# A change to a kernel

A Trainium2 kernel in Tile for eight cores. Each change is traced through the code before it is run; then its result is given, and at the end why.

## The inputs

From the reference program:

~~~python
kernel_name = 'mk_seq_preln_d1_jaxref_r8_5037b3'
~~~

The reference program's inputs, by name, type and shape, before any split over the cores:

~~~text
L0_attn_x: bfloat16 [8, 512, 128]
L0_attn_norm_w: bfloat16 [128]
L0_attn_Wq: bfloat16 [128, 128]
L0_attn_Wk: bfloat16 [128, 128]
L0_attn_Wv: bfloat16 [128, 128]
L0_attn_Wqf: bfloat16 [8, 16]
L0_attn_Wkf: bfloat16 [8, 16]
L0_attn_Wout: bfloat16 [256, 128]
L0_ffn_gate_W: bfloat16 [128, 8]
L0_ffn_mlp_W1: bfloat16 [4, 128, 512]
L0_ffn_mlp_b1: bfloat16 [4, 512]
L0_ffn_mlp_W2: bfloat16 [4, 512, 128]
L0_ffn_mlp_b2: bfloat16 [4, 128]
L0_ffn_kan_ln_g0: bfloat16 [4, 128]
L0_ffn_kan_ln_b0: bfloat16 [4, 128]
L0_ffn_kan_sl_W0: bfloat16 [4, 1024, 256]
L0_ffn_kan_sl_b0: bfloat16 [4, 256]
L0_ffn_kan_ln_g1: bfloat16 [4, 256]
L0_ffn_kan_ln_b1: bfloat16 [4, 256]
L0_ffn_kan_sl_W1: bfloat16 [4, 2048, 128]
L0_ffn_kan_sl_b1: bfloat16 [4, 128]
~~~

## The kernel

This version passes the check below.

~~~python
from contextlib import ExitStack, nullcontext
import numpy as np
from concourse import mybir
from concourse.bass import MemoryType
BF = mybir.dt.bfloat16
F32 = mybir.dt.float32
U32 = mybir.dt.uint32
ALU = mybir.AluOpType
AF = mybir.ActivationFunctionType
AX = mybir.AxisListType
CAP = 96
GRID = [-1.2 + 0.2 * i for i in range(8)]
NEG = -30000.0
SC = 1.0 / (8.0 ** 0.5)
def input_shard_spec():
    return {"L0_attn_x": (("core_a", "core_b", "hbm"), None, None)}
def tables():
    p = np.arange(128)[:, None]
    f = np.arange(128)[None, :]
    t = np.arange(64)[None, :]
    ms = np.where((p >= t) & (p <= t + 64), 0.0, NEG)
    pt = p % 64
    mt = np.where((f >= pt) & (f <= pt + 64), 0.0, NEG)
    mt0 = np.where(f < 64, NEG, mt)
    r8 = np.where((p < 8) & (f % 8 == p), 1.0, 0.0)
    sec = (p % 32) // 8
    cst = np.concatenate([(p % 32 == 0) * 1.0, (sec == 2) * -1.0, (p % 32 == 0) * 1.0 - (sec == 3)], axis=1)
    parts = [
        ("ident", np.eye(128)),
        ("tri", (p < f) * 1.0),
        ("caus", (p <= f) * 1.0),
        ("ms", ms),
        ("mt", mt),
        ("mt0", mt0),
        ("bdm", (p // 8 == f // 8) * 0.5),
        ("r8", r8),
        ("iot", np.broadcast_to(np.arange(1, CAP + 1)[None, :], (128, CAP))),
        ("ioe", np.broadcast_to(np.arange(8)[None, :], (128, 8))),
        ("cst", cst),
    ]
    off, n = {}, 0
    for k, a in parts:
        off[k] = (n, n + a.shape[1])
        n += a.shape[1]
    return np.concatenate([np.asarray(a, np.float32) for _, a in parts], axis=1), off
def kernel(tc, ins, outs, dump=None):
    nc = tc.nc
    out = outs[0]
    V, S, G, T, SY = nc.vector, nc.scalar, nc.gpsimd, nc.tensor, nc.sync
    if dump is None:
        dump = lambda n, t: None
    with ExitStack() as es:
        cp = es.enter_context(tc.tile_pool(name="const", bufs=1))
        wp = es.enter_context(tc.tile_pool(name="work", bufs=3))
        bp = es.enter_context(tc.tile_pool(name="big", bufs=1))
        pst = es.enter_context(tc.tile_pool(name="ps_s", bufs=4, space=MemoryType.PSUM))
        psm = es.enter_context(tc.tile_pool(name="ps_m", bufs=1, space=MemoryType.PSUM))
        psf = es.enter_context(tc.tile_pool(name="ps_f", bufs=2, space=MemoryType.PSUM))
        psy = es.enter_context(tc.tile_pool(name="ps_y", bufs=1, space=MemoryType.PSUM))
        def score_bank(shape=(128, 512), dt=F32, name="sb"):
            return pst.tile(list(shape), dt, name=name, tag="s")
        def misc_bank(shape=(128, 512), dt=F32, name="mb"):
            return psm.tile(list(shape), dt, name=name, tag="m")
        def ffn_bank(shape=(128, 512), dt=F32, name="fb"):
            return psf.tile(list(shape), dt, name=name, tag="f")
        tab, off = tables()
        table = nc.inline_tensor(tab.astype(mybir.dt.np(BF)), name="tables")
        x_sb = cp.tile([128, 4, 128], BF, name="x_sb")
        xin = ins["L0_attn_x"][0].rearrange("(c p) d -> p c d", p=128)
        cb = cp.tile([128, tab.shape[1]], BF, name="cb")
        wqkv = cp.tile([128, 3, 128], BF, name="wqkv")
        wqf = cp.tile([8, 2, 16], BF, name="wqf")
        rows = cp.tile([8, 128], BF, name="rows")
        nrow = cp.tile([1, 128], BF, name="nrow")
        SY.dma_start(out=x_sb[:, 0, :], in_=xin[:, 0, :])
        S.dma_start(out=x_sb[:, 1, :], in_=xin[:, 1, :])
        SY.dma_start(out=x_sb[:, 2, :], in_=xin[:, 2, :])
        S.dma_start(out=x_sb[:, 3, :], in_=xin[:, 3, :])
        S.dma_start(out=nrow[:], in_=ins["L0_attn_norm_w"][None, :])
        SY.dma_start(out=cb[:], in_=table[:])
        S.dma_start(out=wqkv[:, 0, :], in_=ins["L0_attn_Wq"][:, :])
        SY.dma_start(out=wqkv[:, 1, :], in_=ins["L0_attn_Wk"][:, :])
        SY.dma_start(out=wqf[:, 0, :], in_=ins["L0_attn_Wqf"][:, :])
        S.dma_start(out=wqf[:, 1, :], in_=ins["L0_attn_Wkf"][:, :])
        SY.dma_start(out=wqkv[:, 2, :], in_=ins["L0_attn_Wv"][:, :])
        SY.dma_start(out=rows[0:4, :], in_=ins["L0_ffn_kan_ln_g0"][:, :])
        SY.dma_start(out=rows[4:8, :], in_=ins["L0_ffn_kan_ln_b0"][:, :])
        wout = cp.tile([128, 2, 128], BF, name="wout")
        SY.dma_start(out=wout[:], in_=ins["L0_attn_Wout"].rearrange("(k p) d -> p k d", p=128))
        gate = cp.tile([128, 8], BF, name="gate")
        SY.dma_start(out=gate[:], in_=ins["L0_ffn_gate_W"][:, :])
        def tb(name):
            return cb[:, off[name][0]:off[name][1]]
        ident, tri, caus, iot = tb("ident"), tb("tri"), tb("caus"), tb("iot")
        mS, mT, mT0 = tb("ms"), tb("mt"), tb("mt0")
        MT = mybir.EngineType
        first = es.enter_context(ExitStack())
        first.enter_context(tc.manual_schedule(engines={MT.Pool, MT.DVE, MT.PE, MT.Activation}))
        onesb = cp.tile([128, 128], BF, name="onesb")
        zer = cp.tile([128, 288], BF, name="zer")
        V.memset(zer[:], 0.0)
        V.memset(onesb[:], 1.0)
        mhalf = cp.tile([128, 8], F32, name="mhalf")
        V.memset(mhalf[:], -0.5)
        epsz = cp.tile([128, 2, 16], F32, name="epsz")
        V.memset(epsz[:, 0, :], 1e-6)
        V.memset(epsz[:, 1, :], 0.0)
        gbt = cp.tile([128, 8], F32, name="gbt")
        for i in range(8):
            V.memset(gbt[:, i:i + 1], -0.5 * GRID[i])
        wq_e = cp.tile([128, 16, 4, 8], BF, name="wq_e")
        wl_e = cp.tile([128, 16, 4, 8], BF, name="wl_e")
        wk_e = cp.tile([128, 16, 4, 8], BF, name="wk_e")
        V.memset(wk_e[:, :, 0, :], 0.0)
        V.memset(wq_e[:, :, 0, :], 0.0)
        V.memset(wl_e[:], 0.0)
        va = cp.tile([128, 4, 16, 9], BF, name="va")
        vw = cp.tile([128, 4, 16, 9], BF, name="vw")
        V.memset(va[:, :, :, 8:9], 1.0)
        V.memset(vw[:, :, :, 8:9], 1.0)
        V.memset(vw[0:64, 0, :, 8:9], 0.0)
        hT = cp.tile([128, 64 + 512], BF, name="hT")
        hTl = cp.tile([128, 64 + 512], BF, name="hTl")
        V.memset(hT[:, 0:64], 0.0)
        V.memset(hTl[:, 0:64], 0.0)
        kx = cp.tile([128, 4, 64 + 512], BF, name="kx")
        V.memset(kx[:, :, 0:64], 0.0)
        qlb = cp.tile([128, 2, 4, 4, 128], BF, name="qlb")
        qmb = cp.tile([128, 2, 4, 4, 128], BF, name="qmb")
        qab = cp.tile([128, 2, 4, 2, 2, 2, 64], BF, name="qab")
        mex = cp.tile([128, 2, 4, 2, 4, 32], BF, name="mex")
        def zero(eng, t):
            n = len(t.shape)
            names = " ".join("abcdefg"[:n - 1])
            v = t.rearrange("p %s -> p (%s)" % (names, names)).bitcast(F32)
            if eng is S:
                S.copy(v.rearrange("p (a b) -> p a b", b=128), zer[:, 0:256].bitcast(F32)[:, None, :].broadcast_to([128, v.shape[1] // 128, 128]))
            else:
                eng.memset(v, 0.0)
        st = cp.tile([128, 4, 6], F32, name="st")
        mv = cp.tile([128, 4, 2], F32, name="mv")
        hv = cp.tile([128, 4], F32, name="hv")
        hs = cp.tile([128, 4], F32, name="hs")
        ve = cp.tile([128, 4], F32, name="ve")
        s1 = cp.tile([128, 4], F32, name="s1")
        h_sb = cp.tile([128, 4, 128], F32, name="h_sb")
        res = cp.tile([128, 4, 128], F32, name="res")
        idf = cp.tile([128, 128], F32, name="idf")
        gatef = cp.tile([128, 8], F32, name="gatef")
        cst = cp.tile([128, 3], F32, name="cst")
        ioe = cp.tile([128, 8], F32, name="ioe")
        colp = cp.tile([128, 9], F32, name="colp")
        zero(G, mex[:])
        zero(G, qab[:, 0])
        def warm(n):
            ps = psy.tile([128, 288], F32, name="ps_warm", tag="y")
            for _ in range(n):
                T.matmul(ps[:], lhsT=zer[:, 0:128], rhs=zer[:], start=True, stop=True, skip_group_check=True)
        warm(16)
        for a in (0, 2):
            for c in (a, a + 1):
                V.bn_stats(st[:, c, :], x_sb[:, c, :])
                V.bn_aggr(mv[:, c, :], st[:, c, :])
            V.tensor_scalar(hv[:, a:a + 2], mv[:, a:a + 2, 1], 1.0 + 1e-6, 1e-11, ALU.mult, ALU.add)
            G.tensor_tensor(hs[:, a:a + 2], hv[:, a:a + 2], mhalf[:, 0:2], ALU.pow)
        V.tensor_single_scalar(ve[:], mv[:, :, 1], 1e-5, ALU.add)
        G.tensor_tensor(s1[:], ve[:], mhalf[:, 0:4], ALU.pow)
        for t in (qlb[:, 0], qmb[:, 0], qab[:, 1], qlb[:, 1], qmb[:, 1]):
            zero(G, t)
        V.tensor_copy(idf[:], ident)
        V.tensor_copy(cst[:], tb("cst"))
        V.tensor_copy(ioe[:], tb("ioe"))
        onesrow, coq, cok = cst[:, 0:1], cst[:, 1:2], cst[:, 2:3]
        w0 = cp.tile([128, 4, 8, 256], BF, name="w0")
        w0in = ins["L0_ffn_kan_sl_W0"].rearrange("e (p g) f -> p e g f", g=8)
        for e in range(4):
            SY.dma_start(out=w0[:, e], in_=w0in[:, e])
        sb0 = cp.tile([128, 4, 256], BF, name="sb0")
        g1bc = cp.tile([128, 4, 256], BF, name="g1bc")
        SY.dma_start(out=g1bc[:], in_=ins["L0_ffn_kan_ln_g1"][None, :, :].broadcast_to([128, 4, 256]))
        b1r = cp.tile([8, 128], BF, name="b1r")
        for t in range(2):
            SY.dma_start(out=b1r[4 * t:4 * t + 4], in_=ins["L0_ffn_kan_ln_b1"][:, 128 * t:128 * t + 128])
        b1c = cp.tile([128, 2, 4], F32, name="b1c")
        w1 = cp.tile([128, 4, 2, 8, 128], BF, name="w1")
        w1in = ins["L0_ffn_kan_sl_W1"].rearrange("e (t p g) o -> p e t g o", t=2, g=8)
        for e in range(4):
            SY.dma_start(out=w1[:, e], in_=w1in[:, e])
        sb1 = cp.tile([128, 4, 128], BF, name="sb1")
        mw1 = cp.tile([128, 4, 512], BF, name="mw1")
        SY.dma_start(out=mw1[:], in_=ins["L0_ffn_mlp_W1"].rearrange("e k f -> k e f"))
        mb1 = cp.tile([128, 4, 512], BF, name="mb1")
        mw2 = cp.tile([128, 4, 4, 128], BF, name="mw2")
        SY.dma_start(out=mw2[:], in_=ins["L0_ffn_mlp_W2"].rearrange("e (p t) o -> p e t o", t=4))
        mb2 = cp.tile([128, 4, 128], BF, name="mb2")
        ps = misc_bank((128, 2), BF, "ps_nw")
        T.transpose(ps[:, 0:1], nrow[:], ident[0:1, 0:1])
        V.tensor_copy(colp[:, 8:9], ps[:, 0:1])
        g0c, b0c = colp[:, 0:4], colp[:, 4:8]
        nw = colp[:, 8:9]
        ps = score_bank((128, 128), BF, "ps_wqT")
        T.transpose(ps[:], wqkv[:, 0, :], ident)
        wqT = cp.tile([128, 128], BF, name="wqT")
        psw = ps
        ps12 = score_bank((16, 256), F32, "ps_t12")
        r8 = cb[0:8, off["r8"][0]:off["r8"][1]]
        T.matmul(ps12[:, 0:128], lhsT=wqf[:, 0, :], rhs=r8, start=True, stop=True)
        T.matmul(ps12[:, 128:256], lhsT=wqf[:, 1, :], rhs=r8, start=True, stop=True)
        warm(2)
        t12 = cp.tile([16, 256], BF, name="t12")
        bd = cp.tile([128, 128], BF, name="bd")
        def wexp(w, i):
            V.tensor_copy(w[:, :, 1:4, :], wqkv[:, i, :].rearrange("p (h d) -> p h d", d=8)[:, :, None, :].broadcast_to([128, 16, 3, 8]))
        def h_cast(c):
            V.tensor_scalar(h_sb[:, c, :], x_sb[:, c, :], mv[:, c, 0:1], hs[:, c:c + 1], ALU.subtract, ALU.mult)
        def h_transpose(c):
            ps = ffn_bank((128, 128), F32, "ps_hT")
            T.transpose(ps[:], h_sb[:, c, :], idf[:])
            hsl = slice(64 + 128 * c, 192 + 128 * c)
            S.activation(hT[:, hsl], ps[:], AF.Copy, scale=nw)
            V.scalar_tensor_tensor(hTl[:, hsl], ps[:], nw, hT[:, hsl], ALU.mult, ALU.subtract)
        h_cast(0)
        h_cast(1)
        wexp(wk_e, 1)
        wexp(wq_e, 0)
        h_transpose(0)
        h_transpose(1)
        S.copy(t12[:], ps12[:])
        S.copy(wqT[:], psw[:])
        warm(4)
        ps = misc_bank((128, 128), F32, "ps_bd")
        T.matmul(ps[:], lhsT=t12[:, 0:128], rhs=t12[:, 128:256], start=True, stop=True)
        V.tensor_mul(bd[:], ps[:], tb("bdm"))
        def lin_weights():
            ps = misc_bank((128, 128), F32, "ps_wl")
            T.matmul(ps[:], lhsT=wqT[:], rhs=bd[:], start=True, stop=True)
            V.tensor_copy(wl_e[:, :, 1, :], ps[:].rearrange("p (h d) -> p h d", d=8))
            ps = ffn_bank((128, 8), BF, "ps_rows")
            T.transpose(ps[:], rows[:], ident[0:8, 0:8])
            V.tensor_copy(colp[:, 0:8], ps[:])
        qx = cp.tile([128, 4, 512], BF, name="qx")
        ql = cp.tile([128, 4, 512], BF, name="ql")
        def wcols(w, j):
            return w[:, 4 * j:4 * j + 4].rearrange("p a b c -> p (a b c)")
        def qk(a):
            ts_, hs_ = slice(256 * a, 256 * a + 256), slice(64 + 256 * a, 320 + 256 * a)
            for j in range(4):
                ps = score_bank((128, 2, 256), name="ps_qk")
                for i, w in enumerate((wk_e, wq_e)):
                    T.matmul(ps[:, i, :], lhsT=wcols(w, j), rhs=hT[:, hs_], start=(i == 0), stop=False, skip_group_check=True)
                    T.matmul(ps[:, i, :], lhsT=wcols(w, j), rhs=hTl[:, hs_], start=False, stop=True, skip_group_check=True)
                hi = wp.tile([128, 2, 256], BF, name="hi", tag="a", bufs=13)
                S.activation(hi[:], ps[:], AF.Identity, bias=onesrow)
                if True:
                    V.scalar_tensor_tensor(kx[:, j, hs_], hi[:, 0, :], cok, ps[:, 0, :], ALU.mult, ALU.add)
                    V.scalar_tensor_tensor(qx[:, j, ts_], hi[:, 1, :], coq, ps[:, 1, :], ALU.mult, ALU.add)
                if a == 0 and j == 0:
                    lin_weights()
                if a == 0 and j == 3:
                    h_cast(2)
                    h_cast(3)
                yield
            for j in (0, 2):
                ps = score_bank((128, 2, 256), name="ps_ql")
                for i in range(2):
                    T.matmul(ps[:, i, :], lhsT=wcols(wl_e, j + i), rhs=hT[:, hs_], start=True, stop=True)
                S.activation(ql[:, j:j + 2, ts_], ps[:], AF.Identity, bias=onesrow)
                yield
        def vproj(c):
            ps = misc_bank((128, 2, 128), F32, "ps_v")
            for b in range(2):
                hsl = slice(64 + 128 * c - 64 * b, 192 + 128 * c - 64 * b)
                T.matmul(ps[:, b, :], lhsT=hT[:, hsl], rhs=wqkv[:, 2, :], start=True, stop=False)
                T.matmul(ps[:, b, :], lhsT=hTl[:, hsl], rhs=wqkv[:, 2, :], start=False, stop=True)
            V.tensor_copy(va[:, c, :, 0:8], ps[:, 0, :].rearrange("p (h d) -> p h d", d=8))
            S.copy(vw[:, c, :, 0:8], ps[:, 1, :].rearrange("p (h d) -> p h d", d=8))
        x1 = cp.tile([128, 4, 128], F32, name="x1")
        x2f = cp.tile([128, 4, 128], F32, name="x2f")
        x1p = cp.tile([128, 2, 2, 128], F32, name="x1p")
        x2b = cp.tile([128, 4, 128], BF, name="x2b")
        xk = cp.tile([128, 4, 128], BF, name="xk")
        lg = cp.tile([128, 4, 8], F32, name="lg")
        tp = cp.tile([128, 4, 8], F32, name="tp")
        ix = cp.tile([128, 4, 8], U32, name="ix")
        st2 = cp.tile([128, 4, 6], F32, name="st2")
        mv2 = cp.tile([128, 4, 2], F32, name="mv2")
        pv2 = cp.tile([128, 4, 2], F32, name="pv2")
        rs2 = cp.tile([128, 4, 2], F32, name="rs2")
        def spread(c):
            tsl = slice(128 * c, 128 * c + 128)
            for g in range(4):
                rg = slice(32 * g, 32 * g + 32)
                V.tensor_copy(qab[rg, c % 2, :, g % 2, :, g // 2, :], qx[rg, :, tsl].rearrange("p j (b t) -> p j b t", t=64))
            for g in range(4):
                rg = slice(32 * g, 32 * g + 32)
                G.tensor_copy(qlb[rg, c % 2, :, g, :], ql[rg, :, tsl])
        def row_max(c, p):
            for b in range(2):
                ps = score_bank((128, 4, 128), name="sa")
                mask = mT0 if c == 0 and b == 0 else mT
                T.matmul(ps[:], lhsT=ident, rhs=mask[:, None, :].broadcast_to([128, 4, 128]), start=True, stop=False, skip_group_check=True)
                t0 = 128 * c + 64 * b
                for j in range(4):
                    T.matmul(ps[:, j, :], lhsT=qab[:, c % 2, j, p, b].rearrange("p a t -> p (a t)"), rhs=kx[:, j, t0:t0 + 128],
                             start=False, stop=(j == 3), skip_group_check=True)
                V.tensor_reduce(mex[:, c % 2, :, b, p, 0], ps[:], axis=AX.X, op=ALU.max, negate=True)
            V.tensor_copy(mex[:, c % 2, :, :, p + 2, 0], mex[:, c % 2, :, :, p, 0])
            return []
        def put_max(c):
            ps = misc_bank((128, 4, 2, 2, 64), BF, "ps_qm")
            for j in range(4):
                for b in range(2):
                    T.transpose(ps[:, j, b].rearrange("p a t -> p (a t)"), mex[:, c % 2, j, b].rearrange("p a k -> p (a k)"), ident)
            for g in range(4):
                rg = slice(32 * g, 32 * g + 32)
                V.tensor_add(qmb[rg, c % 2, :, g, :].rearrange("p j (b t) -> p j b t", b=2), ps[rg, :, :, g // 2, :],
                             qx[rg, :, 128 * c:128 * c + 128].rearrange("p j (b t) -> p j b t", b=2))
        ys = {}
        def open_y(c):
            ys[c] = psy.tile([128, 2, 16, 9], F32, name="y", tag="y")
            T.matmul(ys[c][:].rearrange("p a b c -> p (a b c)"), lhsT=zer[:, 0:128], rhs=zer[:], start=True, stop=False, skip_group_check=True)
        def linear(c, cc, p):
            out_ = []
            for j in (2 * p, 2 * p + 1):
                ps = score_bank((128, 4, 128), name="sl")
                T.matmul(ps[:], lhsT=kx[:, j, 64 + 128 * cc:192 + 128 * cc], rhs=qlb[:, c % 2, j], start=True, stop=True)
                a = wp.tile([128, 4, 128], BF, name="a", tag="a", bufs=13)
                S.activation(a[:], ps[:], AF.Square)
                if cc == c:
                    G.affine_select(a[:], a[:], [[0, 4], [1, 128]], ALU.is_ge, 0.0, base=0, channel_multiplier=-1)
                out_.append(lambda a=a, j=j: [T.matmul(ys[c][:, 0, 4 * j + g, :], lhsT=a[:, g, :], rhs=va[:, cc, 4 * j + g, :], start=False, stop=False, skip_group_check=True)
                                              for g in range(4)])
            return out_
        def window(c, p):
            out_ = []
            def av(j, pp):
                for g in range(4):
                    h = 4 * j + g
                    for b in range(2):
                        T.matmul(ys[c][64 * b:64 * b + 64, 1, h, :], lhsT=pp[:, b, g, :], rhs=(vw if b == 0 else va)[:, c, h, :],
                                 start=False, stop=(h == 15), skip_group_check=True)
            for j in (2 * p, 2 * p + 1):
                ps = score_bank((128, 2, 4, 64), name="sw")
                T.matmul(ps[:].rearrange("p b g t -> p (b g t)"), lhsT=ident, rhs=mS[:, None, :].broadcast_to([128, 8, 64]), start=True, stop=False, skip_group_check=True)
                for b in range(2):
                    t0, tq = 128 * c + 64 * b, 64 * b
                    T.matmul(ps[:, b], lhsT=kx[:, j, t0:t0 + 128], rhs=qmb[:, c % 2, j, :, tq:tq + 64], start=False, stop=(b == 1), skip_group_check=True)
                pp = wp.tile([128, 2, 4, 64], BF, name="p", tag="a", bufs=13)
                S.activation(pp[:], ps[:], AF.Exp, scale=SC)
                out_.append(lambda j=j, pp=pp: av(j, pp))
            return out_
        def close(c):
            y = ys[c]
            zr = wp.tile([128, 2, 16], F32, name="zr", tag="zr")
            V.tensor_add(zr[:], y[:, :, :, 8], epsz[:])
            V.reciprocal(zr[:], zr[:])
            cat = wp.tile([128, 2, 16, 8], BF, name="cat", tag="cat")
            V.tensor_mul(cat[:].rearrange("p a h d -> p (a h) d"), y[:, :, :, 0:8].rearrange("p a h d -> p (a h) d"),
                         zr[:].rearrange("p a h -> p (a h)")[:, :, None].broadcast_to([128, 32, 8]))
            yield
            ps = misc_bank((128, 2, 128), BF, "ps_cT")
            for k in range(2):
                T.transpose(ps[:, k, :], cat[:, k].rearrange("p a b -> p (a b)"), ident)
            catT = wp.tile([128, 2, 128], BF, name="catT", tag="catT")
            S.copy(catT[:], ps[:])
            yield
            ps = misc_bank((128, 128), F32, "ps_o")
            for k in range(2):
                T.matmul(ps[:], lhsT=catT[:, k, :], rhs=wout[:, k, :], start=(k == 0), stop=(k == 1))
            V.tensor_add(x1[:, c, :], ps[:], res[:, c, :])
            SY.dma_start(out=x1p[64 * (c % 2):64 * (c % 2) + 64, c // 2].rearrange("p j d -> p (j d)"), in_=x1[:, c, :])
            V.bn_stats(st2[:, c, :], x1[:, c, :])
            V.bn_aggr(mv2[:, c, :], st2[:, c, :])
            V.tensor_single_scalar(pv2[:, c, 0:1], mv2[:, c, 1:2], 1e-5, ALU.add)
            V.tensor_scalar(pv2[:, c, 1:2], mv2[:, c, 1:2], 1.0 + 1e-5, 1e-10, ALU.mult, ALU.add)
            G.tensor_tensor(rs2[:, c, :], pv2[:, c, :], mhalf[:, 0:2], ALU.pow)
            yield
            V.tensor_scalar(x2f[:, c, :], x1[:, c, :], mv2[:, c, 0:1], rs2[:, c, 0:1], ALU.subtract, ALU.mult)
            ps = misc_bank((128, 128), F32, "ps_x2T")
            T.transpose(ps[:], x2f[:, c, :], idf[:])
            x2T = wp.tile([128, 128], F32, name="x2T", tag="x2T")
            S.copy(x2T[:], ps[:])
            V.tensor_scalar(xk[:, c, :], x1[:, c, :], mv2[:, c, 0:1], rs2[:, c, 1:2], ALU.subtract, ALU.mult)
            G.tensor_copy(x2b[:, c, :], x2f[:, c, :])
            yield
            ps = misc_bank((128, 8), F32, "ps_lg")
            T.matmul(ps[:], lhsT=x2T[:], rhs=gatef[:], start=True, stop=True)
            V.tensor_copy(lg[:, c, :], ps[:])
            V.max(tp[:, c, :], lg[:, c, :])
            V.max_index(ix[:, c, :], tp[:, c, :], lg[:, c, :])
        fin = cp.tile([128, 4, 128], BF, name="fin")
        ixf = cp.tile([128, 4, 2], F32, name="ixf")
        oh = cp.tile([128, 4, 2, 8], F32, name="oh")
        dl = cp.tile([128, 4], F32, name="dl")
        th = cp.tile([128, 4], F32, name="th")
        wk12 = cp.tile([128, 4, 2], F32, name="wk12")
        wf = cp.tile([128, 4, 2, 8], F32, name="wf")
        wfb = cp.tile([128, 4, 8], BF, name="wfb")
        sel = cp.tile([128, 4, 8], BF, name="sel")
        posm = cp.tile([128, 4, 8], BF, name="posm")
        P = [bp.tile([128, 2, 8, CAP], BF, name="P%d" % i) for i in range(2)]
        def router(c):
            V.tensor_copy(ixf[:, c], ix[:, c, 0:2])
            V.tensor_tensor(oh[:, c], ioe[:, None, :].broadcast_to([128, 2, 8]), ixf[:, c, :, None].broadcast_to([128, 2, 8]), ALU.is_equal)
            V.tensor_add(sel[:, c], oh[:, c, 0], oh[:, c, 1])
            yield
            ps = misc_bank((128, 8), F32, "ps_pos")
            T.matmul(ps[:], lhsT=tri, rhs=sel[:, c, :], start=True, stop=(c % 2 == 0))
            if c % 2:
                T.matmul(ps[:], lhsT=onesb[:], rhs=sel[:, c - 1, :], start=False, stop=True)
            V.scalar_tensor_tensor(posm[:, c, :], ps[:], 1.0, sel[:, c, :], ALU.add, ALU.mult)
            for es_ in (slice(4, 8), slice(0, 4)):
                V.tensor_tensor(P[c // 2][:, c % 2, es_, :], iot[:, None, :].broadcast_to([128, 4, CAP]),
                                posm[:, c, es_, None].broadcast_to([128, 4, CAP]), ALU.is_equal)
        def weights(c):
            V.tensor_sub(dl[:, c:c + 1], tp[:, c, 0:1], tp[:, c, 1:2])
            S.activation(th[:, c:c + 1], dl[:, c:c + 1], AF.Tanh, scale=0.5)
            V.tensor_scalar(wk12[:, c, 0:1], th[:, c:c + 1], 0.5, 0.5, ALU.mult, ALU.add)
            V.tensor_scalar(wk12[:, c, 1:2], th[:, c:c + 1], -0.5, 0.5, ALU.mult, ALU.add)
            V.tensor_mul(wf[:, c], oh[:, c], wk12[:, c, :, None].broadcast_to([128, 2, 8]))
            V.tensor_add(wfb[:, c], wf[:, c, 0], wf[:, c, 1])
        def kan0(hf, bank):
            c0 = 2 * hf
            h0 = bp.tile([128, 4, CAP], F32, name="h0", tag="h0%d" % hf, bufs=1)
            ps = bank((128, 4, CAP), name="ps_g")
            for c in range(2):
                T.matmul(ps[:], lhsT=xk[:, c0 + c, :], rhs=P[hf][:, c, 4:8, :], start=(c == 0), stop=(c == 1))
            for e in range(4):
                S.activation(h0[:, e, :], ps[:, e, :], AF.Identity, bias=b0c[:, e:e + 1], scale=g0c[:, e:e + 1])
            mvz = wp.tile([CAP, 4, 2], F32, name="mvz", tag="mvz%d" % hf, bufs=1)
            stz = wp.tile([CAP, 4, 6], F32, name="stz", tag="stz%d" % hf, bufs=1)
            pz = wp.tile([CAP, 4], F32, name="pz", tag="pz%d" % hf, bufs=1)
            rz = wp.tile([CAP, 4], F32, name="rz", tag="rz%d" % hf, bufs=1)
            dg = bp.tile([CAP, 4, CAP], BF, name="dg", tag="dg%d" % hf, bufs=1)
            zn = bp.tile([CAP, 4, 256], BF, name="zn", tag="zn%d" % hf, bufs=1)
            h1 = bp.tile([128, 2, 4, CAP], F32, name="h1", tag="h1%d" % hf, bufs=1)
            q0s = []
            def basis(g):
                t0 = wp.tile([128, 4, CAP], BF, name="t0", tag="t0%d" % hf, bufs=2)
                S.activation(t0[:], h0[:], AF.Tanh, bias=gbt[:, g:g + 1], scale=0.5)
                q0 = wp.tile([128, 4, CAP], BF, name="q0", tag="q0%d" % hf, bufs=3)
                V.tensor_mul(t0[:], t0[:], t0[:])
                V.tensor_scalar(q0[:], t0[:], -1.0, 1.0, ALU.mult, ALU.add)
                q0s.append(q0)
            def layer(z, i, g):
                for e in (2 * i, 2 * i + 1):
                    T.matmul(z[:, e % 2, :], lhsT=q0s[g][:, e, :], rhs=w0[:, e, g, :], start=(g == 0 and e % 2 == 0), stop=False, skip_group_check=True)
            def norm(z, i):
                for e in (2 * i, 2 * i + 1):
                    T.matmul(z[:, e % 2, :], lhsT=onesb[:, 0:CAP], rhs=sb0[:, e, :], start=False, stop=True, skip_group_check=True)
                for e in (2 * i, 2 * i + 1):
                    V.bn_stats(stz[:, e, :], z[:, e % 2, :])
                    V.bn_aggr(mvz[:, e, :], stz[:, e, :])
                esl = slice(2 * i, 2 * i + 2)
                V.tensor_single_scalar(pz[:, esl], mvz[:, esl, 1], 1e-5, ALU.add)
                G.tensor_tensor(rz[:, esl], pz[:, esl], mhalf[0:CAP, 0:2], ALU.pow)
                for e in (2 * i, 2 * i + 1):
                    V.scalar_tensor_tensor(zn[:, e, :], z[:, e % 2, :], mvz[:, e, 0:1], g1bc[0:CAP, e, :], ALU.subtract, ALU.mult)
                for e in (2 * i, 2 * i + 1):
                    V.tensor_scalar(dg[:, e, :], ident[0:CAP, 0:CAP], rz[:, e:e + 1], None, ALU.mult)
            if hf:
                z = [score_bank((CAP, 2, 256), name="ps_zz%d" % i) for i in range(2)]
            else:
                z = [bank((CAP, 2, 256), name="ps_z%d" % i) for i in range(2)]
            yield
            for g in range(8):
                basis(g)
                for i in range(2):
                    layer(z[i], i, g)
                yield
            for i in range(2):
                norm(z[i], i)
                yield
            for t in range(2):
                ps = bank((128, 4, CAP), F32, "ps_h1")
                for e in range(4):
                    T.matmul(ps[:, e, :], lhsT=zn[:, e, 128 * t:128 * t + 128], rhs=dg[:, e, :], start=True, stop=True)
                V.tensor_add(h1[:, t], ps[:], b1c[:, t, :, None].broadcast_to([128, 4, CAP]))
            H1[hf] = h1
        def slots(hf, bank):
            c0 = 2 * hf
            PT = bp.tile([CAP, 8, 256], BF, name="PT", tag="PT%d" % hf, bufs=1)
            for c in range(2):
                ps = bank((CAP, 8, 128), BF, "ps_PT")
                for e in range(8):
                    T.transpose(ps[:, e, :], P[hf][:, c, e, :], ident)
                S.copy(PT[:, :, 128 * c:128 * c + 128], ps[:])
            ps = bank((CAP, 8), F32, "ps_ws")
            for e in range(8):
                for c in range(2):
                    T.matmul(ps[:, e:e + 1], lhsT=P[hf][:, c, e, :], rhs=wfb[:, c0 + c, e:e + 1], start=(c == 0), stop=(c == 1))
            ws = wp.tile([CAP, 8], F32, name="ws", tag="ws%d" % hf, bufs=1)
            V.tensor_copy(ws[:], ps[:])
            ym = bp.tile([CAP, 8, 128], BF, name="ym", tag="ym%d" % hf, bufs=1)
            SL[hf] = (PT, ws, ym)
        def kan1(hf, bank):
            h1, (PT, ws, ym) = H1[hf], SL[hf]
            q1s = []
            def basis(g):
                t1 = wp.tile([128, 2, 4, CAP], BF, name="t1", tag="t1%d" % hf, bufs=2)
                S.activation(t1[:], h1[:], AF.Tanh, bias=gbt[:, g:g + 1], scale=0.5)
                V.tensor_mul(t1[:], t1[:], t1[:])
                q1 = wp.tile([128, 2, 4, CAP], BF, name="q1", tag="q1%d" % hf, bufs=2)
                V.tensor_scalar(q1[:], t1[:], -1.0, 1.0, ALU.mult, ALU.add)
                q1s.append(q1)
            ps = bank((CAP, 4, 128), name="ps_k1")
            for g in range(8):
                basis(g)
                for e in range(4):
                    for t in range(2):
                        T.matmul(ps[:, e, :], lhsT=q1s[g][:, t, e, :], rhs=w1[:, e, t, g, :], start=(g == 0 and t == 0 and e == 0), stop=False, skip_group_check=True)
                yield
            for e in range(4):
                T.matmul(ps[:, e, :], lhsT=onesb[:, 0:CAP], rhs=sb1[:, e, :], start=False, stop=(e == 3), skip_group_check=True)
            V.tensor_mul(ym[:, 4:8, :], ps[:], ws[:, 4:8, None].broadcast_to([CAP, 4, 128]))
        def mlp(hf, bank):
            PT, ws, ym = SL[hf]
            c0 = 2 * hf
            xg = bp.tile([128, 4, CAP], BF, name="xg", tag="xg%d" % hf, bufs=1)
            ps = bank((128, 4, CAP), name="ps_xg")
            for c in range(2):
                T.matmul(ps[:], lhsT=x2b[:, c0 + c, :], rhs=P[hf][:, c, 0:4, :], start=(c == 0), stop=(c == 1))
            V.tensor_copy(xg[:], ps[:])
            hb = bp.tile([128, 4, 4, CAP], BF, name="hb", tag="hb%d" % hf, bufs=1)
            for e in range(4):
                ps = bank((128, 4, CAP), name="ps_hb")
                for t in range(4):
                    T.matmul(ps[:, t, :], lhsT=mw1[:, e, t::4], rhs=xg[:, e, :], start=True, stop=False)
                    T.matmul(ps[:, t, :], lhsT=mb1[:, e, t::4], rhs=onesb[:, 0:CAP], start=False, stop=True)
                S.activation(hb[:, e], ps[:], AF.Gelu)
            ps = bank((CAP, 4, 128), name="ps_m2")
            for e in range(4):
                for t in range(4):
                    T.matmul(ps[:, e, :], lhsT=hb[:, e, t, :], rhs=mw2[:, e, t, :], start=(t == 0), stop=False)
                T.matmul(ps[:, e, :], lhsT=onesb[:, 0:CAP], rhs=mb2[:, e, :], start=False, stop=True)
            V.tensor_mul(ym[:, 0:4, :], ps[:], ws[:, 0:4, None].broadcast_to([CAP, 4, 128]))
        def combine(hf, bank, more=False):
            PT, ws, ym = SL[hf]
            if more:
                ps = bank((128, 2, 128), F32, "ps_c")
                for j in range(2):
                    for e in range(8):
                        T.matmul(ps[:, j, :], lhsT=PT[:, e, j::2], rhs=ym[:, e, :], start=(e == 0), stop=(e == 7))
                V.tensor_add(fin[:, 2 * hf:2 * hf + 2, :], ps[:], fin[:, 2 * hf:2 * hf + 2, :])
                return
            ps = bank((128, 2, 128), F32, "ps_c")
            order = (4, 5, 6, 7, 0, 1, 2, 3) if hf == 0 else (0, 1, 2, 3, 4, 5, 6, 7)
            for e in order:
                for j in range(2):
                    T.matmul(ps[:, j, :], lhsT=PT[:, e, j::2], rhs=ym[:, e, :], start=(e == order[0] and j == 0), stop=(e == order[-1]), skip_group_check=True)
            V.tensor_add(fin[:, 2 * hf:2 * hf + 2, :], ps[:], x1p[:, hf])
        H1, SL = {}, {}
        def run(avs):
            for f in avs:
                f()
        def drain(g):
            for _ in g:
                pass
        def half0():
            yield from kan0(0, ffn_bank)
            yield
            slots(0, ffn_bank)
            yield
            yield from kan1(0, ffn_bank)
        drain(qk(0))
        spread(0)
        row_max(0, 0)
        row_max(0, 1)
        h_transpose(2)
        h_transpose(3)
        vproj(0)
        put_max(0)
        for k in range(4):
            V.tensor_scalar(res[:, k, :], x_sb[:, k, :], mv[:, k, 0:1], s1[:, k:k + 1], ALU.subtract, ALU.mult)
        for k in range(4):
            G.tensor_add(res[:, k, :], res[:, k, :], x_sb[:, k, :])
        late, state = [], {"y": 0, "chain": None, "wait": False}
        def chain(c):
            yield from close(c)
            yield from router(c)
        def pop():
            c, fs = late[0]
            if c != state["y"]:
                if not state["wait"]:
                    if state["chain"] is not None:
                        drain(state["chain"])
                    state["chain"] = chain(state["y"])
                    next(state["chain"])
                    state["wait"] = True
                    return False
                state["wait"] = False
                state["y"] = c
                open_y(c)
            late.pop(0)
            run(fs)
            return True
        def step(c, f):
            fs = f()
            if fs:
                late.append((c, fs))
            moved = state["wait"]
            if state["chain"] is not None:
                next(state["chain"], None)
            while len(late) > 2:
                if not pop():
                    break
        open_y(0)
        spread(1)
        for t in (sb0, sb1, mb1, mb2):
            G.memset(t[:], 0.0)
        G.tensor_copy(gatef[:], gate[:])
        SY.dma_start(out=sb0[0:1], in_=ins["L0_ffn_kan_sl_b0"][None, :, :])
        SY.dma_start(out=sb1[0:1], in_=ins["L0_ffn_kan_sl_b1"][None, :, :])
        SY.dma_start(out=mb1[0:1], in_=ins["L0_ffn_mlp_b1"][None, :, :])
        SY.dma_start(out=mb2[0:1], in_=ins["L0_ffn_mlp_b2"][None, :, :])
        vproj(1)
        early = half0()
        for c in range(4):
            step(c, lambda: linear(c, c, 0))
            if c < 3:
                step(c, lambda: row_max(c + 1, 0))
            step(c, lambda: linear(c, c, 1))
            if c < 3:
                step(c, lambda: row_max(c + 1, 1))
            if c == 0:
                for _ in qk(1):
                    step(c, lambda: None)
                vproj(2)
                vproj(3)
                ps = misc_bank((128, 2, 4), BF, "ps_b1")
                T.transpose(ps[:].rearrange("p t e -> p (t e)"), b1r[:], ident[0:8, 0:8])
                V.tensor_copy(b1c[:], ps[:])
            for cc in range(c - 1, -1, -1):
                for p in range(2):
                    step(c, lambda: linear(c, cc, p))
            if c < 2:
                spread(c + 2)
            if c < 3:
                put_max(c + 1)
            step(c, lambda: window(c, 0))
            step(c, lambda: window(c, 1))
        drain(state["chain"])
        while late:
            pop()
        first.close()
        drain(chain(3))
        weights(0), weights(1)
        drain(kan0(1, score_bank))
        weights(2), weights(3)
        ps = misc_bank((1, 2, 8), F32, "ps_cnt")
        for c in range(4):
            T.matmul(ps[:, c // 2, :], lhsT=onesb[:, 0:1], rhs=sel[:, c, :], start=(c % 2 == 0), stop=(c % 2 == 1))
        cnt = cp.tile([1, 1], U32, name="cnt")
        V.tensor_reduce(cnt[:], ps[:], axis=AX.XY, op=ALU.max)
        most = nc.values_load(cnt[:], engines=(mybir.EngineType.PE, mybir.EngineType.Activation, mybir.EngineType.DVE, mybir.EngineType.Pool), min_val=0, max_val=256)
        slots(1, score_bank)
        mlp(1, score_bank)
        drain(early)
        drain(kan1(1, score_bank))
        mlp(0, ffn_bank)
        combine(0, ffn_bank)
        combine(1, misc_bank)
        with tc.If(most > CAP):
            for hf in range(2):
                for r in range(1, -(-256 // CAP)):
                    rest = wp.tile([128, 2, 8], BF, name="rest", tag="rest")
                    V.tensor_single_scalar(rest[:], posm[:, 2 * hf:2 * hf + 2, :], float(-CAP * r), ALU.add)
                    for c in range(2):
                        V.tensor_tensor(P[hf][:, c], iot[:, None, :].broadcast_to([128, 8, CAP]),
                                        rest[:, c, :, None].broadcast_to([128, 8, CAP]), ALU.is_equal)
                    drain(kan0(hf, score_bank if hf else ffn_bank))
                    slots(hf, score_bank if hf else ffn_bank)
                    drain(kan1(hf, score_bank if hf else ffn_bank))
                    mlp(hf, score_bank if hf else ffn_bank)
                    combine(hf, misc_bank, more=True)
        dump("x1", x1)
        dump("lg", lg)
        dump("fin", fin)
        every = cp.tile([128, 8, 512], BF, name="every")
        with tc.collective(replica_groups=[list(range(8))], shared_outs=[every[:]], sems=1) as cc:
            (recv,) = cc.sems
            cc.remote_dma_broadcast_einops(every[:], fin[:].rearrange("p c d -> p (c d)"), remote_sem=recv, repeat="R p f -> S p R f")
            cc.wait_inc(recv, 16, acquire=[every[:]])
        for hf in range(2):
            SY.dma_start(out=out[:, 256 * hf:256 * hf + 256, :].rearrange("r (p j) d -> p r (j d)", j=2), in_=every[:, :, 256 * hf:256 * hf + 256])
~~~

## The check

Each version is built for the chip and then run in the instruction-level simulator with its race detector on. The run must end, and the outputs must be finite and agree with the reference within bounds. A version can fail by a data race, a semaphore race, a deadlock, NaN or inf, wrong values, a read of memory that it has not written, or a refusal by the build. The simulator fills memory that was never written with NaN and refuses most reads of bytes that still belong to an earlier tile. Tile gives a tile its slot at its first write; tiles of one tag take their slots in the order in which the code first writes them, while other ready work may be reordered; a deadlock over slots is found when the kernel is built.

## Change 1, to the kernel above

~~~diff
--- before.py
+++ after.py
@@ -218,13 +218,14 @@
             T.transpose(ps[:], h_sb[:, c, :], idf[:])
             hsl = slice(64 + 128 * c, 192 + 128 * c)
             S.activation(hT[:, hsl], ps[:], AF.Copy, scale=nw)
-            V.scalar_tensor_tensor(hTl[:, hsl], ps[:], nw, hT[:, hsl], ALU.mult, ALU.subtract)
+            return lambda: V.scalar_tensor_tensor(hTl[:, hsl], ps[:], nw, hT[:, hsl], ALU.mult, ALU.subtract)
         h_cast(0)
         h_cast(1)
         wexp(wk_e, 1)
         wexp(wq_e, 0)
-        h_transpose(0)
-        h_transpose(1)
+        lows = [h_transpose(0), h_transpose(1)]
+        for f in lows:
+            f()
         S.copy(t12[:], ps12[:])
         S.copy(wqT[:], psw[:])
         warm(4)
@@ -564,16 +565,6 @@
             yield from kan1(0, ffn_bank)
         drain(qk(0))
         spread(0)
-        row_max(0, 0)
-        row_max(0, 1)
-        h_transpose(2)
-        h_transpose(3)
-        vproj(0)
-        put_max(0)
-        for k in range(4):
-            V.tensor_scalar(res[:, k, :], x_sb[:, k, :], mv[:, k, 0:1], s1[:, k:k + 1], ALU.subtract, ALU.mult)
-        for k in range(4):
-            G.tensor_add(res[:, k, :], res[:, k, :], x_sb[:, k, :])
         late, state = [], {"y": 0, "chain": None, "wait": False}
         def chain(c):
             yield from close(c)
@@ -604,32 +595,44 @@
             while len(late) > 2:
                 if not pop():
                     break
+        def bias_rows():
+            for t in (sb0, sb1, mb1, mb2):
+                G.memset(t[:], 0.0)
+            SY.dma_start(out=sb0[0:1], in_=ins["L0_ffn_kan_sl_b0"][None, :, :])
+            SY.dma_start(out=sb1[0:1], in_=ins["L0_ffn_kan_sl_b1"][None, :, :])
+            SY.dma_start(out=mb1[0:1], in_=ins["L0_ffn_mlp_b1"][None, :, :])
+            SY.dma_start(out=mb2[0:1], in_=ins["L0_ffn_mlp_b2"][None, :, :])
+            ps = misc_bank((128, 2, 4), BF, "ps_b1")
+            T.transpose(ps[:].rearrange("p t e -> p (t e)"), b1r[:], ident[0:8, 0:8])
+            V.tensor_copy(b1c[:], ps[:])
+        early = half0()
+        row_max(0, 0)
+        row_max(0, 1)
         open_y(0)
+        step(0, lambda: linear(0, 0, 0))
+        lows = [h_transpose(2), h_transpose(3)]
         spread(1)
-        for t in (sb0, sb1, mb1, mb2):
-            G.memset(t[:], 0.0)
-        G.tensor_copy(gatef[:], gate[:])
-        SY.dma_start(out=sb0[0:1], in_=ins["L0_ffn_kan_sl_b0"][None, :, :])
-        SY.dma_start(out=sb1[0:1], in_=ins["L0_ffn_kan_sl_b1"][None, :, :])
-        SY.dma_start(out=mb1[0:1], in_=ins["L0_ffn_mlp_b1"][None, :, :])
-        SY.dma_start(out=mb2[0:1], in_=ins["L0_ffn_mlp_b2"][None, :, :])
-        vproj(1)
-        early = half0()
+        put_max(0)
+        for f in lows:
+            f()
+        vproj(0)
         for c in range(4):
-            step(c, lambda: linear(c, c, 0))
+            if c:
+                step(c, lambda: linear(c, c, 0))
+            step(c, lambda: linear(c, c, 1))
             if c < 3:
                 step(c, lambda: row_max(c + 1, 0))
-            step(c, lambda: linear(c, c, 1))
+            step(c, lambda: window(c, 0))
             if c < 3:
                 step(c, lambda: row_max(c + 1, 1))
+            step(c, lambda: window(c, 1))
             if c == 0:
+                for k in range(4):
+                    V.tensor_scalar(res[:, k, :], x_sb[:, k, :], mv[:, k, 0:1], s1[:, k:k + 1], ALU.subtract, ALU.mult)
+                    G.tensor_add(res[:, k, :], res[:, k, :], x_sb[:, k, :])
+                G.tensor_copy(gatef[:], gate[:])
                 for _ in qk(1):
                     step(c, lambda: None)
-                vproj(2)
-                vproj(3)
-                ps = misc_bank((128, 2, 4), BF, "ps_b1")
-                T.transpose(ps[:].rearrange("p t e -> p (t e)"), b1r[:], ident[0:8, 0:8])
-                V.tensor_copy(b1c[:], ps[:])
             for cc in range(c - 1, -1, -1):
                 for p in range(2):
                     step(c, lambda: linear(c, cc, p))
@@ -637,8 +640,9 @@
                 spread(c + 2)
             if c < 3:
                 put_max(c + 1)
-            step(c, lambda: window(c, 0))
-            step(c, lambda: window(c, 1))
+                vproj(c + 1)
+            if c == 1:
+                bias_rows()
         drain(state["chain"])
         while late:
             pop()
~~~

### Trace

1. The diff, hunk by hunk.
 - `h_transpose` now returns a lambda holding `V.scalar_tensor_tensor(hTl...)`. It touches PSUM tag "f" (2 slots), `hT` and `hTl`.
 - The first pair of calls collects `lows` and runs both.
 - The old block after `spread(0)` is removed (row_max, transposes 2/3, vproj(0), put_max(0), `res`).
 - `bias_rows()` gathers the bias memsets, their DMAs and the `b1c` transpose (tag "m").
 - A new prologue runs row_max(0,*), open_y(0), linear(0,0,0), transposes 2/3, spread(1), put_max(0), `lows`, vproj(0).
 - In the loop, windows move ahead of the off-diagonal linears; `res` and `gatef` move to c == 0, before `qk(1)`; vproj(c+1) ends each trip with c < 3; `bias_rows` runs at c == 1.

2. Can the deferred lambdas exhaust tag "f"? Pool, DVE, PE and Activation are under `tc.manual_schedule`, so a slot whose release lies later in the code than the next allocation could block. First pair: two `ps_hT` tiles fill both slots, and `for f in lows: f()` follows at once. The next user is `ps_rows` in `lin_weights`, inside `qk(0)`, after both reads. Second pair: spread(1) has no PSUM tile and put_max(0) uses `misc_bank`; `early = half0()` is an unstarted generator that only `drain(early)` advances. No third "f" tile is requested while two are held.

3. Do the lambdas keep the right values? `ps` and `hsl` are locals of each `h_transpose` call, so each lambda has its own. `hT[:, hsl]` is written by the Activation op traced earlier. The first `hTl` readers are `qk(0)` for columns 64..319, and `qk(1)` at c = 0 and vproj(2) for columns 320 onward. All are traced after the relevant `f()`.

4. Prologue inputs. row_max(0,p) reads `qab[:,0]` from spread(0) and `kx` columns 0..191, covered by the memset of 0..63 and qk(0)'s 64..319. Its mex write precedes put_max(0). h_cast(2) and h_cast(3) ran in qk(0) at j == 3, before transposes 2/3. linear(0,0,0) reads `qlb[:,0,0..1]`, zeroed and then filled by Pool, and `kx` 64..191. vproj(0) reads `hT`/`hTl` 0..191, written by the memsets and the first pair. The order is sound.

5. Is `va` read before vproj(0)? `step(0, lambda: linear(0, 0, 0))` only appends a closure: late = 1, and `while len(late) > 2` does not pop. vproj(0) is traced next. In the loop linear(0,0,1) gives 2, the row_max step adds none, and window(0,0) gives 3 and pops the first linear. By then `va[:,0]` and `vw[:,0]` are written.

6. Trip c = 0. row_max(1,0) reads `qab[:,1]` from spread(1) and `kx` 128..319, all from qk(0). window(0,0) reads `qmb[:,0]` from put_max(0). After window(0,1) late is [W00, W01]. The `res` loop reads `mv`, `s1`, `x_sb`, all written before. qk(1)'s six yields leave late at 2. spread(2) overwrites `qab[:,0]` and `qlb[:,0]` after every score matmul of c = 0 was traced; it reads `qx`/`ql` 256..383 from qk(1). put_max(1) and vproj(1) follow.

7. Trip c = 1. L110 pops W00, and L111 pops W01, leaving two entries of c = 1. W10 makes 3: the head has c = 1 against y = 0, so chain(0) starts, its first part reads `ys[0]`, and `wait` becomes True. The row_max(2,1) step advances the chain and then pop calls open_y(1). All c = 0 contributions were popped before `close(0)` read the bank, and those reads precede the new tile of tag "y" (one slot). row_max(2) reads `kx` 256..447, supplied by both qk calls.

8. Middle and last trips. At c = 2, W20 triggers chain(1) after draining chain(0); at c = 3, W30 triggers chain(2) after the leftovers of c = 2 are popped. Could the final `while late: pop()` start a chain never drained? c = 3 has six more linear steps after its windows, so y is already 3 and the tail pops only c = 3 entries. At `drain(state["chain"])` chain(2) is already complete, and chain(3) is drained explicitly.

9. Tag "a" has 13 slots. Late holds at most 3 entries before a new pair, so at most 8 tiles are live; during qk(1) there are 4 plus transient `hi` tiles. In the loop, score tiles are each read by DVE or Activation right after their matmuls, so there the four "s" slots have backward releases only.

10. The accumulation order changes: does `stop=(h == 15)` on a window before later linears close anything? open_y writes all 288 columns with `start=True`, clearing and then setting the bits. The Trainium skill (PSUM) says `last_mm` has no observable effect and that matmuls without `first_mm` add where the bit is set. Linears still go to `ys[c][:, 0]` with `start=False`, and `skip_group_check=True` is on all. Only the fp32 summation order changes, and only between half 0's own terms, which keep their order.

11. Misc bank, one slot. put_max, vproj, each section of `close`, `router` and `bias_rows` write and read their tile within one stretch containing no yield. No second "m" tile is requested while one awaits a later read.

12. Parity buffers. put_max(c+1) writes `qmb[:, (c+1)%2]`, last read by window(c-1). row_max(c+1) writes that parity of `mex`, last read by put_max(c-1). spread(3) at c = 1 comes after the linears (1,1) and (1,0), and after row_max(1). Tile tracks these write-after-read edges, and each reader is traced before its writer.

13. Later readers of moved writes. `gatef` and `res` are written at c = 0; their first read is in chain(0) at c = 1. `b1c`, `sb0`, `sb1`, `mb1`, `mb2` are written at c = 1; first reads come in kan0(1), after the loop. vproj(2) and vproj(3) run at the ends of c = 1 and c = 2, before windows or linears that read them. The SY DMAs wait on Pool memsets that do not depend on SY.

14. Forecast: no fault survives. The riskiest new access is the pair of `ps_hT` banks held across spread(1) and put_max(0); it closes because put_max allocates from `misc_bank` and `f()` runs before any further "f" tile. Next is the early linear closure, closed by `while len(late) > 2`. A pass is expected.

Verdict before the run: it passes the check (chance of passing: 90 in 100).

### Result

The version passed the check.

## Why change 1 passed

A near version read memory that it had not written, or went out of bounds:

~~~text
concourse.bass_interp.WorkerFailure: Worker process crashed during simulation: 1 (exit code 1), 2 (exit code 1), 3 (exit code 1), 4 (exit code 1), 5 (exit code 1), 6 (exit code 1), 7 (exit code 1), 8 (exit code 1)
Worker 1 raised RuntimeError: Attempt to read data for sbuf tensor gatef_188 (id: 40) accessed memory that's uninitialized
(The other workers' errors are in this exception's `raised`, and on stderr.)
~~~

From that version to this one:

~~~diff
--- before.py
+++ after.py
@@ -597,5 +597,4 @@
                     break
         def bias_rows():
-            G.tensor_copy(gatef[:], gate[:])
             for t in (sb0, sb1, mb1, mb2):
                 G.memset(t[:], 0.0)
@@ -632,4 +631,5 @@
                     V.tensor_scalar(res[:, k, :], x_sb[:, k, :], mv[:, k, 0:1], s1[:, k:k + 1], ALU.subtract, ALU.mult)
                     G.tensor_add(res[:, k, :], res[:, k, :], x_sb[:, k, :])
+                G.tensor_copy(gatef[:], gate[:])
                 for _ in qk(1):
                     step(c, lambda: None)
~~~

The change could most easily have broken at the Pool write of `gatef`, the float32 copy of the gate weights. The rule, taken from the code and confirmed by the message, is that `G.tensor_copy(gatef[:], gate[:])` must be traced before the first matmul with `rhs=gatef[:]`.

That matmul is in the last section of `close`. chain(0) starts at `window(1, 0)`, and later steps of c = 1 resume it once each: `row_max(2, 1)` (transposes), `window(1, 1)` (`ps_o`), `linear(1, 0, 0)` (`x2T`) and `linear(1, 0, 1)` (`ps_lg`). So the read falls inside trip c = 1, before that trip ends with `bias_rows()`.

The near version made the copy inside `bias_rows()`, after the read, and its run stopped with "sbuf tensor gatef_188 ... uninitialized". This version has the copy at c = 0, ahead of `for _ in qk(1)`, a whole trip earlier. In the kernel before the change it stood ahead of the loop. The bias rows and `b1c` may stay in `bias_rows()`, since they are first read after the loop.

On a chip. No chip run of this version is shown, and a pass in the simulator leaves that open.

The trace in hindsight. Step 13 decided it: `gatef` written at c = 0, first read in chain(0) at c = 1. It did not count to the exact section, which comes at `linear(1, 0, 1)`.

Step 13 also says of `sb1`, `mb1` and `mb2` "first reads come in kan0(1)". Only `sb0` and `b1c` are read there; `mb1` and `mb2` are first read in `mlp(1, score_bank)` and `sb1` in `drain(early)`, all still after the loop.

Step 10 says "Only the fp32 summation order changes". No element's order changes: linears keep their order in half 0 and windows theirs in half 1.

The pass settles, for the simulator, the doubts over tags "f", "a" and "m".

To carry over. When a write is moved into a helper called late in a loop trip, count which `step` call resumes the generator to its first read, and check that the write is traced before that step.
